# Gated rotary attention layer with an FP8-rounded output projection

A Trainium2 kernel in raw Bass, and a series of changes to it. Each change is traced through the code, then its result is given.

The 32 sequences are handled as eight groups of `GB` = 4, each `T` = 368 columns wide. Every engine runs the same software pipeline through `steps`, in which step k works mainly on different stages of groups k-1 to k+3; steps 1 to 4 run in a `Fori` loop and the rest are unrolled, with Vector ending in `last_steps`. PE does the products and transposes, ACT the Silu and PSUM copies, Pool the rotary products, powers and most of the second normalisation, and Vector the statistics, gates and residual joins. Many buffers exist twice, most of them chosen by `par`, and counting semaphores such as `yn_ready`, `yt_ready` and `yT_ready` order the engines. After the steps the normalised output in `yT` is scaled, rounded to the FP8 grid, multiplied by `wq`, added to the kept residual and stored.

## The inputs

The reference program's inputs, by name, type and shape:

~~~text
x: float32 [32, 750, 8]
L0_tok_W: float32 [128, 128]
L0_tok_b: float32 [128]
L0_attn_ln_g: float32 [1]
L0_attn_uv_w: float32 [640, 128]
L0_attn_uv_b: float32 [640]
L0_attn_gamma: float32 [2, 128]
L0_attn_beta: float32 [2, 128]
L0_attn_w_bias: float32 [255]
L0_attn_o_w: float32 [128, 256]
L0_attn_o_b: float32 [128]
L0_ffn_weight: float32 [128, 128]
~~~

## The kernel

This version passes the check below. Parts that the changes do not touch are left out, as marked.

~~~python
import numpy as np
import concourse.bass as bass
import concourse.mybir as mybir
from concourse.alu_op_type import AluOpType as ALU
from contextlib import ExitStack
F32 = mybir.dt.float32
F32R = mybir.dt.float32r
BF16 = mybir.dt.bfloat16
I32 = mybir.dt.int32
ACT = mybir.ActivationFunctionType
AX = mybir.AxisListType.X
SEQS, FRAMES, CHANNELS = 32, 750, 8
PATCH, STRIDE = 16, 8
S = (FRAMES - PATCH) // STRIDE + 1
D = 128
E = 256
GB = 4
G = SEQS // GB
T = GB * S
TILE = (0, 128, T - 128)
NT = len(TILE)
REPEAT = 2 * 128 - TILE[2]
EPS = 1e-5
FP8_MAX = 448.0
EXPONENT_BITS = 0x7F800000
LEAST_EXPONENT = 2.0 ** -6
ROUNDER = 1.5 * 2.0 ** 20
ROUND_LEAST = ROUNDER * LEAST_EXPONENT
BY_ACT = 2
(C_BU0, C_BU1, C_BBASE, C_GQ, C_GK, C_BQ, C_BK, C_GQS, C_GKS, C_BQS, C_BKS, C_LNG, C_BBASES) = range(13)
NCOL = 13
R_B, R_OB, R_VB, NROW = 0, D, 2 * D, 2 * D + E
FILL = (5, 6, 6, 10)
FOLD = 32
K_ID, K_COS, K_SIN, NCONST = 0, D, D + S, D + 2 * S
def build(nc, patches, tok_w, uv_t, o_t, ffn_w, cols, rows, bias_t, consts, out):
    ctx = ExitStack()
    with ctx:
        def sb(name, shape, dt=F32):
            return ctx.enter_context(nc.sbuf_tensor(name, shape, dt))
        def sem(name):
            return ctx.enter_context(nc.semaphore(name))
# ... lines 43 to 53 left out
        row2 = sb("row2", [2, NROW], F32R)
        obias = sb("obias", [128, D])
        row1 = sb("row1", [1, D])
        ones2 = sb("ones2", [2, 128], F32R)
        zeros = sb("zeros", [128, 512], BF16)
        tq = sb("tq", [128, S])
        tk = sb("tk", [128, S])
        expo = sb("expo", [128, 2 * NT])
        warm = sb("warm", [128, 2])
        least = sb("least", [128, 1])
        ident = con[:, K_ID:K_ID + 128]
        xT = [sb(f"xT{p}", [D, T]) for p in (0, 1)]
        xn = [sb(f"xn{p}", [128, NT, D]) for p in (0, 1)]
        xnTh = [sb(f"xnTh{p}", [D, T], F32R) for p in (0, 1)]
        xnTl = [sb(f"xnTl{p}", [D, T], F32R) for p in (0, 1)]
        base = [sb(f"base{p}", [D, T]) for p in (0, 1)]
        bswp = [sb(f"bswp{p}", [D, T]) for p in (0, 1)]
        pcos = [sb(f"pcos{p}", [D, T]) for p in (0, 1)]
        psin = [sb(f"psin{p}", [D, T]) for p in (0, 1)]
# ... lines 73 to 77 left out
        prod = [sb(f"prod{p}", [128, 2, T]) for p in (0, 1)]
        yn = [sb(f"yn{p}", [128, NT, D]) for p in (0, 1)]
        ssum = sb("ssum", [S, T])
        hcur = [sb(f"hcur{p}", [128, NT * D]) for p in (0, 1)]
        bn1, bn2 = sb("bn1", [128, NT, 6]), sb("bn2", [128, NT, 6])
        mv1, mv2 = sb("mv1", [128, NT, 2]), sb("mv2", [128, NT, 2])
        guard = sb("guard", [128, NT])
        powin1, powin2 = sb("powin1", [128, 2 * NT]), sb("powin2", [128, NT])
        rr1, rr2 = sb("rr1", [128, 2 * NT]), sb("rr2", [128, NT])
        nmr2 = sb("nmr2", [128, NT])
        ra1 = [sb(f"ra1{p}", [128, NT]) for p in (0, 1)]
        nmra = [sb(f"nmra{p}", [128, NT]) for p in (0, 1)]
        rxg = sb("rxg", [128, NT])
        nmrx = sb("nmrx", [128, NT])
        h2 = sb("h2", [128, G * NT * D])
        yT = sb("yT", [D, G * T])
        amax = sb("amax", [128, G + 1])
        wmag = sb("wmag", [128, 8])
        xmag = sb("xmag", [128, 8])
        wexp = sb("wexp", [128, D], I32)
        wrnd = sb("wrnd", [128, 3, D])
        wq = sb("wq", [128, D], BF16)
        expn = [sb(f"expn{p}", [128, 2 * T], I32) for p in (0, 1)]
        magic = [sb(f"magic{p}", [128, 2 * T]) for p in (0, 1)]
        summed = [sb(f"summed{p}", [128, 2 * T]) for p in (0, 1)]
        yq = [sb(f"yq{p}", [128, 2 * T], BF16) for p in (0, 1)]
        zz = [sb(f"zz{p}", [128, NT * D]) for p in (0, 1)]
        bank = [ctx.enter_context(nc.psum_tensor(f"bank{i}", [128, 512], F32)) for i in range(8)]
        h_ps, tr_ps, ring, kv_ps, so_ps = (bank[0], bank[4]), bank[1], bank[2:4], bank[5:7], bank[7]
        ffn_ps = [ring, kv_ps]
        x_in = [sem(f"x_in{p}") for p in (0, 1)]
        tokw_in, uv_in, wo_in = sem("tokw_in"), sem("uv_in"), sem("wo_in")
        row_in, col_in, con_in, bias_in, ffnw_in = (sem(n) for n in ("row_in", "col_in", "con_in", "bias_in", "ffnw_in"))
        swapped = [sem(f"swapped{p}") for p in (0, 1)]
        setup, rows_ready, wq_ready = sem("setup"), sem("rows_ready"), sem("wq_ready")
        expo_ready, ones_ready, parts_ready = sem("expo_ready"), sem("ones_ready"), sem("parts_ready")
        half_scaled, obias_in, biased_ready = sem("half_scaled"), sem("obias_in"), sem("biased_ready")
        wswp_ready, swp_ready, swp_silu = sem("wswp_ready"), sem("swp_ready"), sem("swp_silu")
        wexp_ready, row1_in = sem("wexp_ready"), sem("row1_in")
        pow0_ready, resid_ready = sem("pow0_ready"), sem("resid_ready")
        zeros_ready, rest_ready, sum1_ready = sem("zeros_ready"), sem("rest_ready"), sem("sum1_ready")
        warm_ready, wuvh_ready, wuvl_ready = sem("warm_ready"), sem("wuvh_ready"), sem("wuvl_ready")
        wmax_part, wmax_all, xmax_part, xmax_all = (sem(n) for n in ("wmax_part", "wmax_all", "xmax_part", "xmax_all"))
        h_ready, xt_ready, ring_ready, qk_ready, kv_ready, o_ready, yt_ready, ffn_ready = (
            sem(n) for n in ("h_ready", "xt_ready", "ring_ready", "qk_ready", "kv_ready", "o_ready", "yt_ready", "ffn_ready"))
        res_ready, xn_ready, xnT_ready, silu_done, yT_ready, xs_ready, z_ready = (
            sem(n) for n in ("res_ready", "xn_ready", "xnT_ready", "silu_done", "yT_ready", "xs_ready",
                             "z_ready"))
        cos_ready, p_ready, pow1_ready, pow2_ready, kern_ready, yn_ready, out_ready = (
            sem(n) for n in ("cos_ready", "p_ready", "pow1_ready", "pow2_ready", "kern_ready", "yn_ready", "out_ready"))
        (raw1, mean1, guard1, powin1_ready, gain_ready, scale_ready, raw2, mean2, powin2_ready, offset2_ready,
         prod_ready, half_ready, rope_ready, h2_ready, h2_kept, sum_ready, low_ready, q_exp, q_magic, q_sum, yq_ready, scales_ready,
         out_scale_ready) = (
            sem(n) for n in ("raw1", "mean1", "guard1", "powin1_ready", "gain_ready", "scale_ready", "raw2", "mean2",
                             "powin2_ready", "offset2_ready", "prod_ready", "half_ready", "rope_ready", "h2_ready",
                             "h2_kept", "sum_ready", "low_ready", "q_exp", "q_magic", "q_sum", "yq_ready",
                             "scales_ready", "out_scale_ready"))
        yn_rest_ready = sem("yn_rest_ready")
        amax_ready, last_ready = sem("amax_ready"), sem("last_ready")
        out_done = sem("out_done")
        block = ctx.enter_context(nc.Block())
        class Group:
            def __init__(self, half, c):
                self.half, self.c = half, c
                self.par = c % 2
                self.n = 2 * half + c
                self.pair = half + c // 2
            def __add__(self, d):
                return Group(self.half, self.c + d)
            def there(self):
                return not isinstance(self.n, int) or 0 <= self.n < G
            def first(self):
                return isinstance(self.n, int) and self.n == 0
            def late(self):
                return isinstance(self.n, int) and self.n >= G - 3
            def last(self):
                return isinstance(self.n, int) and self.n == G - 1
        def wait(eng, s, value):
            if not isinstance(value, int) or value > 0:
                eng.wait_ge(s, value)
        def wait_apart(eng, s, value, passed, count):
            if not isinstance(value, int):
                eng.wait_ge(passed, count)
            wait(eng, s, value)
        FIRST, LOOP_FROM, LOOP_TO = -3, 1, 5
        def steps(eng, step, to=G):
            for k in range(FIRST, LOOP_FROM):
                step(Group(0, k))
            with eng.Fori(0, (LOOP_TO - LOOP_FROM) // 2) as i:
                step(Group(i, LOOP_FROM))
                step(Group(i, LOOP_FROM + 1))
            for k in range(LOOP_TO, to + 1):
                step(Group(0, k))
        def scores_bank(g):
            return h_ps[(g.n + 1) % 2] if g.late() else so_ps
        def store_tiles(eng, n):
            rows_of = h2[:, bass.ts(n, NT * D)].rearrange("p (j d) -> p j d", j=NT)
            eng.dma_start(out[n * T:n * T + 256, :].rearrange("(j p) d -> p j d", p=128),
                          rows_of[:, 0:2, :]).then_inc(out_done, 16)
        def store_ends(eng, q):
            rows_of = h2[:, bass.ts(q, 2 * NT * D)].rearrange("p (g j d) -> p g j d", g=2, j=NT)
            to = out[bass.ts(q, 2 * T), :].rearrange("(g t) d -> g t d", g=2)
            eng.dma_start(to[:, 256:T, :].rearrange("g t d -> t g d"), rows_of[REPEAT:128, :, 2, :]).then_inc(out_done, 16)
        def per_batch(ap, b):
            return ap[:, b * S:(b + 1) * S]
        def by_seq(ap):
            return ap.rearrange("p (b s) -> p b s", b=GB)
        def every_seq(ap, n=128):
            return ap.unsqueeze(1).to_broadcast([n, GB, S])
        @block.sync
        def _(sp):
            def load_x(g):
                sp.dma_start(xT[g.par][:, :], patches[:, bass.ts(g.n, T)]).then_inc(x_in[g.par], 16)
# ... lines 191 to 201 left out
            def step(k):
                g = k + 3
                if g.there() and g.c >= 2:
                    wait(sp, h_ready, g.n - 1)
                    load_x(g)
                g = k + 1
                if g.there() and not g.last():
                    wait(sp, silu_done, 5 * g.n + 1)
                    for lo, hi in ((0, 64), (64, 0)):
                        sp.dma_start(bswp[g.par][lo:lo + 64, :], base[g.par][hi:hi + 64, :]).then_inc(swapped[g.par], 16)
# ... lines 212 to 219 left out
        def _(pe):
            mm = nc.tensor.matmul
            def ring_use(g, j):
                wait(pe, silu_done, 5 * g.n + j - 1)
                return ring[(g.c + j) % 2]
            def split_product(to, w, x, first, last):
                mm(to, w[0], x[0], start=first, stop=False)
                mm(to, w[1], x[0], start=False, stop=False)
                return mm(to, w[0], x[1], start=False, stop=last)
            def project_features(g, j, lo):
                ps = ring_use(g, j)
                w = wuvh[:, lo:lo + 128], wuvl[:, lo:lo + 128]
                split_product(ps[:, 0:T], w, (xnTh[g.par][:, :], xnTl[g.par][:, :]), True, True).then_inc(ring_ready, 1)
            def keep_clock(bank_, times):
                for _ in range(times):
                    mm(bank_[:, :], zeros[:, 0:128], zeros[:, :], start=True, stop=True)
            pe.wait_ge(zeros_ready, 1)
            keep_clock(kv_ps[1], FILL[0])
            def scores(g):
                if g.there():
                    if g.late():
                        pe.wait_ge(res_ready, min(g.n + 2, G))
                    else:
                        wait(pe, h2_ready, g.n)
                    wait(pe, rope_ready, 2 * (g.n + 1))
                    for b in range(GB):
                        last = mm(per_batch(scores_bank(g)[0:S, :], b), per_batch(kT[g.par], b), per_batch(qT[g.par], b),
                                  start=True, stop=True)
                    last.then_inc(qk_ready, 1)
            def transpose_output(g):
                if g.there():
                    if g.last():
                        keep_clock(kv_ps[1], FILL[3])
                        pe.wait_ge(yn_rest_ready, 1)
                    wait(pe, yn_ready, g.n + 1)
                    if (g + 3).there():
                        wait(pe, low_ready, g.n + 4)
                    else:
                        wait(pe, low_ready, G)
                        wait(pe, yT_ready, g.n)
                    for j, t0 in enumerate(TILE):
                        last = nc.tensor.transpose(tr_ps[:, t0:t0 + 128], yn[g.par][:, j, :], ident)
                    last.then_inc(yt_ready, 1)
            def step(k):
                g = k + 1
                if g.there():
                    if g.c == 0:
                        pe.wait_ge(wuvl_ready, 1)
                    wait(pe, low_ready, g.n + 1)
                    project_features(g, 0, 2 * E)
                if g.last():
                    pe.wait_ge(wswp_ready, 1)
# ... lines 272 to 311 left out
                if g.there():
                    if g.c == 0:
                        keep_clock(kv_ps[1], FILL[1])
                        pe.wait_ge(con_in, 16)
                    wait(pe, xn_ready, g.n + 1)
                    for j, t0 in enumerate(TILE):
                        last = nc.tensor.transpose(tr_ps[:, t0:t0 + 128], xn[g.par][:, j, :], ident)
                    last.then_inc(xt_ready, 1)
                    if g.c == 0:
                        keep_clock(kv_ps[1], FILL[2])
                g = k
                if g.there():
                    wait(pe, silu_done, 5 * g.n + 3)
                    wait(pe, prod_ready, 2 * g.n)
                    wait(pe, kern_ready, g.n + 1)
                    for c in range(2):
                        for b in range(GB):
                            last = mm(per_batch(kv_ps[c], b), vv[g.par][:, b, c * 128:(c + 1) * 128],
                                      per_batch(kern[g.par], b), start=True, stop=True)
                        last.then_inc(kv_ready, 1)
                if k.last():
                    transpose_output(k + -2)
                g = k + 1
                if g.last():
                    scores(g)
                if g.there():
                    for c in range(2):
                        project_features(g, 3 + c, c * 128)
                g = k
                if g.there():
                    if g.c == 0:
                        pe.wait_ge(wo_in, 16)
                    wait(pe, kern_ready, g.n + 1)
                    if g.late():
                        pe.wait_ge(h2_ready, g.n)
                    for c in range(2):
                        wait(pe, prod_ready, 2 * g.n + c + 1)
                        for j, t0 in enumerate(TILE):
                            last = mm(so_ps[:, j * D:(j + 1) * D], prod[g.par][:, c, t0:t0 + 128], wo[:, c, :],
                                      start=(j == 0 and c == 0), stop=(j == NT - 1 and c == 1))
                    last.then_inc(o_ready, 1)
                if not (k + 1).last():
                    transpose_output(k + -1)
            steps(pe, step)
            pe.wait_ge(wq_ready, 1)
            for q in range(G // 2):
                wait(pe, z_ready, 2 * (q - 1))
                pe.wait_ge(yq_ready, q + 1)
                for g in range(2):
                    if g == 1 and q == G // 2 - 1:
                        pe.wait_ge(yq_ready, q + 2)
                    for j, t0 in enumerate(TILE):
                        last = mm(ffn_ps[q % 2][g][:, j * D:(j + 1) * D], yq[q % 2][:, g * T + t0:g * T + t0 + 128],
                                  wq[:, :], start=True, stop=True)
                    last.then_inc(ffn_ready, 1)
        @block.scalar
        def _(act):
            run = nc.scalar.activation
            act.dma_start(row1[:, :], rows[0:D * FOLD // NROW, :].rearrange("a b -> (a b)").unsqueeze(0)).then_inc(row1_in, 16)
            act.dma_start(wtok[:, :], tok_w).then_inc(tokw_in, 16)
            act.wait_ge(warm_ready, 1)
            run(warm[:, 1:2], warm[:, 0:1], ACT.Silu)
            act.wait_ge(uv_in, 16)
            run(wuvh[:, :], wuv[:, :], ACT.Copy).then_inc(wuvh_ready, 1)
            def silu(g, j, to, src, **kw):
                wait(act, ring_ready, 5 * g.n + j + 1)
                run(to, src, ACT.Silu, **kw).then_inc(silu_done, 1)
            def swap_weights():
                for part, w in enumerate((wuvh, wuvl)):
                    for lo, hi in ((0, D // 2), (D // 2, 0)):
                        last = run(wswp[:, part, lo:lo + D // 2], w[:, 2 * E + hi:2 * E + hi + D // 2], ACT.Copy)
                last.then_inc(wswp_ready, 1)
            def transposed_output(g):
                if g.there():
                    wait(act, yt_ready, g.n + 1)
                    run(yT[:, bass.ts(g.n, T)], tr_ps[:, 0:T], ACT.Copy).then_inc(yT_ready, 1)
            def step(k):
                g = k + 1
                if g.there():
                    if g.c == 0:
                        act.wait_ge(col_in, 16)
                    wait(act, p_ready, g.n - 1)
                    silu(g, 0, base[g.par][:, :], ring[g.c % 2][:, 0:T], bias=col[:, C_BBASE:C_BBASE + 1])
                if g.last():
                    act.wait_ge(swp_ready, 1)
                    run(bswp[g.par][:, :], scores_bank(g)[:, 0:T], ACT.Silu,
                        bias=col[:, C_BBASES:C_BBASES + 1]).then_inc(swp_silu, 1)
                    transposed_output(k + -2)
                g = k + 2
                if g.there():
                    wait(act, scale_ready, g.n + 1)
                    wait(act, xt_ready, g.n - 1)
                    for j in range(NT):
                        last = run(xn[g.par][:, j, :], h_ps[g.par][:, j * D:(j + 1) * D], ACT.Identity,
                                   scale=rxg[:, j:j + 1], bias=nmrx[:, j:j + 1])
                    last.then_inc(xn_ready, 1)
                g = k + -1
                if g.there() and (g + 2).there():
                    wait(act, h2_ready, g.n + 1)
                    run(h2[:, bass.ts(g.n, NT * D)], hcur[g.par][:, :], ACT.Copy).then_inc(h2_kept, 1)
                g = k + 1
                if g.there():
                    wait(act, kv_ready, 2 * (g.n - 1))
                    for half in range(2):
                        silu(g, 1 + half, vv[g.par][:, 2 * half:2 * half + 2, :],
                             ring[(g.c + 1 + half) % 2][0:S, :].rearrange("p (b e) -> p b e", b=2))
                if isinstance(k.n, int) and k.n == LOOP_TO:
                    swap_weights()
                g = k + 2
                if g.there():
                    wait(act, xt_ready, g.n + 1)
                    run(xnTh[g.par][:, :], tr_ps[:, 0:T], ACT.Copy).then_inc(xnT_ready, 1)
                g = k + 1
                if g.there():
                    wait(act, prod_ready, 2 * (g.n - 1))
                    for c in range(2):
                        silu(g, 3 + c, uT[g.par][:, c, :], ring[(g.c + 3 + c) % 2][:, 0:T],
                             bias=col[:, C_BU0 + c:C_BU0 + c + 1])
                g = k + 2
                if g.there():
                    wait(act, resid_ready, g.n + 1)
                    for j in range(NT):
                        last = run(h2[:, bass.ds(g.n * (NT * D) + j * D, D)], h_ps[g.par][:, j * D:(j + 1) * D],
                                   ACT.Identity, scale=ra1[g.par][:, j:j + 1], bias=nmra[g.par][:, j:j + 1])
                    last.then_inc(res_ready, 1)
                g = k + -1
                if k.last() or g.last():
                    wait(act, offset2_ready, g.n + 1)
                    for j in range(NT - 1 if g.last() else 0, NT):
                        last = run(yn[g.par][:, j, :], hcur[g.par][:, j * D:(j + 1) * D], ACT.Identity,
                                   scale=rr2[:, j:j + 1], bias=nmr2[:, j:j + 1])
                    last.then_inc(yn_rest_ready if g.last() else yn_ready, 1)
                if not (k + 2).last():
                    transposed_output(k + -1)
            steps(act, step)
            act.wait_ge(yT_ready, G)
            act.wait_ge(scales_ready, 1)
            def scale_in(q):
                y = yT[:, T:2 * T] if q == 0 else yT[:, bass.ts(q, 2 * T)]
                run(y, y, ACT.Copy, scale=xmag[:, 2:3]).then_inc(xs_ready, 1)
            def scale_out(q):
                for g in range(2):
                    n = 2 * q + g
                    act.wait_ge(ffn_ready, n + 1)
                    wait(act, out_ready, n - 1)
                    run(zz[g][:, :], ffn_ps[q % 2][g][:, 0:NT * D], ACT.Copy, scale=xmag[:, 4:5]).then_inc(z_ready, 1)
            def rounder(q):
                act.wait_ge(q_exp, q + 1)
                run(magic[q % 2][:, :], expn[q % 2][:, :].bitcast(F32), ACT.Relu, scale=ROUNDER,
                    bias=least[:, :]).then_inc(rest_ready, 1)
            for q in range(G // 2):
                scale_in(q)
            act.wait_ge(out_scale_ready, 1)
            act.wait_ge(yq_ready, 1)
            rounder(2)
            scale_out(0)
            act.wait_ge(yq_ready, 2)
            rounder(3)
            scale_out(1)
            scale_out(2)
            for n in (G - 2, G - 1):
                act.wait_ge(last_ready, n - (G - 2) + 1)
                store_tiles(act, n)
            store_ends(act, G // 2 - 1)
        @block.gpsimd
        def _(pool):
            nc.gpsimd.memset(warm[:, :], 0.0).then_inc(warm_ready, 1)
            nc.gpsimd.memset(expo[:, :], -0.5).then_inc(expo_ready, 1)
            pool.wait_ge(parts_ready, 1)
            for i in range(2):
                pool.dma_start(row2[i:i + 1, :], rowp[:, i, :]).then_inc(rows_ready, 16)
            pool.wait_ge(expo_ready, 1)
            pool.wait_ge(wuvh_ready, 1)
            nc.gpsimd.tensor_tensor(wuvl[:, :], wuv[:, :], wuvh[:, :].bitcast(F32), ALU.subtract).then_inc(wuvl_ready, 1)
            pool.wait_ge(con_in, 16)
            def cosines(g):
                if g.there():
                    wait(pool, silu_done, 5 * g.n + 1)
                    wait(pool, rope_ready, 2 * (g.n - 1))
                    nc.gpsimd.tensor_tensor(by_seq(pcos[g.par][:, :]), by_seq(base[g.par][:, :]),
                                            every_seq(con[:, K_COS:K_COS + S]), ALU.mult).then_inc(cos_ready, 1)
            def sines(g):
                if g.there():
                    if g.last():
                        pool.wait_ge(swp_silu, 1)
                    else:
                        wait(pool, swapped[g.par], 32 * (g.pair + 1))
                    nc.gpsimd.tensor_tensor(by_seq(psin[g.par][:, :]), by_seq(bswp[g.par][:, :]),
                                            every_seq(con[:, K_SIN:K_SIN + S]), ALU.mult).then_inc(p_ready, 1)
            def output_bias(g):
                if g.there():
                    if g.c == 0:
                        pool.wait_ge(obias_in, 16)
                    wait(pool, res_ready, g.n + 1)
                    h = h2[:, bass.ts(g.n, NT * D)].rearrange("p (j d) -> p j d", j=NT)
                    nc.gpsimd.tensor_tensor(h, h, obias[:, :].unsqueeze(1).to_broadcast([128, NT, D]),
                                            ALU.add).then_inc(biased_ready, 1)
            def second_powers(g):
                if g.there():
                    wait(pool, powin2_ready, g.n + 1)
                    if g.late():
                        pool.wait_ge(yn_ready, g.n)
                    nc.gpsimd.tensor_tensor(rr2[:, :], powin2[:, :], expo[:, 0:NT], ALU.pow).then_inc(pow2_ready, 1)
            def second_output(g):
                if g.there():
                    wait_apart(pool, offset2_ready, g.n + 1, con_in, 16)
                    for j in range(NT):
                        last = nc.gpsimd.tensor_scalar(yn[g.par][:, j, :], hcur[g.par][:, j * D:(j + 1) * D],
                                                       rr2[:, j:j + 1], nmr2[:, j:j + 1], ALU.mult, ALU.add)
                    last.then_inc(yn_ready, 1)
            def first_powers(g):
                if g.there():
                    wait(pool, powin1_ready, g.n + 1)
                    if g.first():
                        nc.gpsimd.tensor_tensor(rr1[:, NT:], powin1[:, NT:], expo[:, NT:], ALU.pow).then_inc(pow0_ready, 1)
                        nc.gpsimd.tensor_tensor(rr1[:, 0:NT], powin1[:, 0:NT], expo[:, 0:NT], ALU.pow).then_inc(pow1_ready, 1)
                    else:
                        nc.gpsimd.tensor_tensor(rr1[:, :], powin1[:, :], expo[:, :], ALU.pow).then_inc(pow1_ready, 1)
            def step(k):
                cosines(k + 1)
                if (k + 1).last():
                    sines(k + 1)
                    output_bias(k)
                    output_bias(k + 1)
                    second_powers(k + -1)
                else:
                    if not k.last():
                        output_bias(k)
                    second_powers(k + -1)
                    sines(k + 1)
                if k.there() and not k.last():
                    second_output(k + -1)
                first_powers(k + 3)
                if k.first():
                    pool.wait_ge(wmax_part, 1)
                    nc.gpsimd.partition_all_reduce(wmag[:, 1:2], wmag[:, 0:1], 128,
                                                   bass.bass_isa.ReduceOp.max).then_inc(wmax_all, 1)
            steps(pool, step)
            pool.wait_ge(xmax_part, 1)
            nc.gpsimd.partition_all_reduce(xmag[:, 1:2], xmag[:, 0:1], 128, bass.bass_isa.ReduceOp.max).then_inc(xmax_all, 1)
            pool.wait_ge(q_magic, 2)
            nc.gpsimd.tensor_tensor(summed[1][:, :], yT[:, bass.ts(1, 2 * T)], magic[1][:, :], ALU.add).then_inc(sum1_ready, 1)
            pool.wait_ge(h2_kept, G - 2)
            for n in range(G - 2):
                pool.wait_ge(z_ready, n + 1)
                h = h2[:, bass.ts(n, NT * D)]
                nc.gpsimd.tensor_tensor(h, zz[n % 2][:, :], h, ALU.add).then_inc(out_ready, 1)
        @block.vector
        def _(dve):
            v = nc.vector
            done = [0]
            def link(ins):
                done[0] += 1
                ins.then_inc(setup, 1)
                dve.wait_ge(setup, done[0])
# ... lines 567 to 573 left out
            def ropes_of_beta():
                dve.wait_ge(col_in, 16)
                for t, b, bs in ((tq, C_BQ, C_BQS), (tk, C_BK, C_BKS)):
                    link(v.tensor_scalar(t[:, :], con[:, K_COS:K_COS + S], col[:, b:b + 1], None, ALU.mult))
                    link(v.scalar_tensor_tensor(t[:, :], con[:, K_SIN:K_SIN + S], col[:, bs:bs + 1], t[:, :],
                                                ALU.mult, ALU.add))
            def weight_maximum():
                dve.wait_ge(ffnw_in, 16)
                v.tensor_reduce(wmag[:, 0:1], wffn[:, :], AX, ALU.max, apply_absolute_value=True).then_inc(wmax_part, 1)
            def weight_scale():
                dve.wait_ge(wmax_all, 1)
                link(v.tensor_scalar(wmag[:, 5:6], wmag[:, 1:2], 1e-12, None, ALU.max))
                link(v.reciprocal(wmag[:, 6:7], wmag[:, 5:6]))
                link(v.tensor_scalar(wmag[:, 2:3], wmag[:, 6:7], FP8_MAX, None, ALU.mult))
                v.reciprocal(wmag[:, 3:4], wmag[:, 2:3])
            def scale_weight():
                link(v.tensor_scalar(wrnd[:, 0, :], wffn[:, :], wmag[:, 2:3], FP8_MAX, ALU.mult, ALU.min))
                v.tensor_scalar(wexp[:, :], wrnd[:, 0, :].bitcast(I32), EXPONENT_BITS, None,
                                ALU.bitwise_and).then_inc(wexp_ready, 1)
            def quantise_weight():
                dve.wait_ge(wexp_ready, 1)
                link(v.tensor_scalar(wrnd[:, 1, :], wexp[:, :].bitcast(F32), LEAST_EXPONENT, ROUNDER, ALU.max, ALU.mult))
                link(v.tensor_tensor(wrnd[:, 2, :], wrnd[:, 0, :], wrnd[:, 1, :], ALU.add))
                v.tensor_tensor(wq[:, :], wrnd[:, 2, :], wrnd[:, 1, :], ALU.subtract).then_inc(wq_ready, 1)
            def residual_gain(g):
                v.tensor_scalar(ra1[g.par][:, :], rr1[:, 0:NT], 1.0, None, ALU.add)
                v.scalar_tensor_tensor(nmra[g.par][:, :], mv1[:, :, 0], -1.0, rr1[:, 0:NT], ALU.mult, ALU.mult).then_inc(resid_ready, 1)
            def gate(g, c):
                if g.there():
                    wait(dve, silu_done, 5 * g.n + 5)
                    wait(dve, kv_ready, 2 * g.n + c + 1)
                    v.scalar_tensor_tensor(prod[g.par][:, c, :], kv_ps[c][:, 0:T], 1.0 / D, uT[g.par][:, c, :],
                                           ALU.mult, ALU.mult).then_inc(prod_ready, 1)
            def rotate(g, c):
                if g.there():
                    wait(dve, cos_ready, g.n + 1)
                    to, t, gg = ((qT, tq, C_GQ), (kT, tk, C_GK))[c]
                    v.scalar_tensor_tensor(by_seq(to[g.par][:, :]), by_seq(pcos[g.par][:, :]), col[:, gg:gg + 1],
                                           every_seq(t[:, :]), ALU.mult, ALU.add).then_inc(half_ready, 1)
            def rotate_rest(g):
                if g.there():
                    wait(dve, p_ready, g.n + 1)
                    for c, (to, gs) in enumerate(((qT, C_GQS), (kT, C_GKS))):
                        wait(dve, half_ready, 2 * g.n + c + 1)
                        v.scalar_tensor_tensor(to[g.par][:, :], psin[g.par][:, :], col[:, gs:gs + 1],
                                               to[g.par][:, :], ALU.mult, ALU.add).then_inc(rope_ready, 1)
            def join(g):
                if g.there():
                    wait(dve, biased_ready, g.n + 1)
                    wait(dve, o_ready, g.n + 1)
                    v.tensor_tensor(hcur[g.par][:, :], so_ps[:, 0:NT * D], h2[:, bass.ts(g.n, NT * D)],
                                    ALU.add).then_inc(h2_ready, 1)
            def second_statistics(g):
                if g.there():
                    wait(dve, h2_ready, g.n + 1)
                    for j in range(NT):
                        last = v.bn_stats(bn2[:, j, :], hcur[g.par][:, j * D:(j + 1) * D])
                    last.then_inc(raw2, 1)
            def second_means(g):
                if g.there():
                    wait_apart(dve, raw2, g.n + 1, con_in, 16)
                    for j in range(NT):
                        last = v.bn_aggr(mv2[:, j, :], bn2[:, j, :])
                    last.then_inc(mean2, 1)
            def second_variances(g):
                if g.there():
                    wait(dve, mean2, g.n + 1)
                    v.tensor_scalar(powin2[:, :], mv2[:, :, 1], EPS, None, ALU.add).then_inc(powin2_ready, 1)
            def second_offset(g):
                if g.there():
                    wait(dve, pow2_ready, g.n + 1)
                    v.scalar_tensor_tensor(nmr2[:, :], mv2[:, :, 0], -1.0, rr2[:, :],
                                           ALU.mult, ALU.mult).then_inc(offset2_ready, 1)
                    if not (g + 1).there():
                        wait(dve, offset2_ready, g.n + 1)
                        for j in range(NT - 1):
                            last = v.tensor_scalar(yn[g.par][:, j, :], hcur[g.par][:, j * D:(j + 1) * D],
                                                   rr2[:, j:j + 1], nmr2[:, j:j + 1], ALU.mult, ALU.add)
                        last.then_inc(yn_ready, 1)
            def largest(g):
                if g.there():
                    wait(dve, yn_ready, g.n + 1)
                    if g.last():
                        dve.wait_ge(yn_rest_ready, 1)
                    v.tensor_reduce(amax[:, bass.ds(g.n, 1)], yn[g.par][:, :, :].rearrange("p j d -> p (j d)"), AX,
                                    ALU.max, apply_absolute_value=True).then_inc(amax_ready, 1)
            def scores_with_bias(g):
                if g.there():
                    if g.c == 0:
                        dve.wait_ge(bias_in, 16)
                    wait(dve, qk_ready, g.n + 1)
                    v.tensor_tensor(by_seq(ssum[:, :]), by_seq(scores_bank(g)[0:S, 0:T]), every_seq(biasT[:, :], S),
                                    ALU.add).then_inc(sum_ready, 1)
            def relu_squared(g):
                if g.there():
                    wait(dve, sum_ready, g.n + 1)
                    v.scalar_tensor_tensor(kern[g.par][:, :], ssum[:, :], 0.0, ssum[:, :],
                                           ALU.max, ALU.mult).then_inc(kern_ready, 1)
# ... lines 672 to 686 left out
            def first_statistics(g):
                if g.there():
                    wait(dve, h_ready, g.n + 1)
                    for j in range(NT):
                        last = v.bn_stats(bn1[:, j, :], h_ps[g.par][:, j * D:(j + 1) * D])
                    last.then_inc(raw1, 1)
            def first_means(g):
                if g.there():
                    wait_apart(dve, raw1, g.n + 1, con_in, 16)
                    for j in range(NT):
                        last = v.bn_aggr(mv1[:, j, :], bn1[:, j, :])
                    last.then_inc(mean1, 1)
# ... lines 699 to 706 left out
            def low_bits(g):
                if g.there():
                    wait(dve, xnT_ready, g.n + 1)
                    v.tensor_tensor(xnTl[g.par][:, :], tr_ps[:, 0:T], xnTh[g.par][:, :].bitcast(F32),
                                    ALU.subtract).then_inc(low_ready, 1)
            def step(k):
                join(k + -1)
                gains(k + 2)
                second_statistics(k + -1)
                scores_with_bias(k)
                if (k + 1).last():
                    relu_squared(k)
                    rotate(k + 1, 0)
                    rotate(k + 1, 1)
                    rotate_rest(k + 1)
                    second_means(k + -1)
                    second_variances(k + -1)
                    gate(k, 0)
                    return
                second_means(k + -1)
                relu_squared(k)
                second_variances(k + -1)
                first_statistics(k + 3)
                rotate(k + 1, 0)
                first_means(k + 3)
                second_offset(k + -1)
                first_variances(k + 3)
                gate(k, 0)
                if isinstance(k.n, int) and k.n == LOOP_TO:
                    weight_scale()
                    scale_weight()
                rotate(k + 1, 1)
                gate(k, 1)
                low_bits(k + 2)
                rotate_rest(k + 1)
                largest(k + -1)
                if isinstance(k.n, int) and k.n == FIRST:
                    ropes_of_beta()
                if isinstance(k.n, int) and k.n == -1:
                    weight_maximum()
            def last_steps():
                k = Group(0, G - 1)
                scores_with_bias(k)
                gate(k + -1, 1)
                relu_squared(k)
                second_offset(k + -2)
                quantise_weight()
                join(k + -1)
                second_statistics(k + -1)
                gate(k, 0)
                gate(k, 1)
                second_means(k + -1)
                second_variances(k + -1)
                join(k)
                second_offset(k + -1)
                second_statistics(k)
                second_means(k)
                second_variances(k)
                largest(k + -2)
                largest(k + -1)
                second_offset(k)
                largest(k)
            steps(dve, step, G - 2)
            last_steps()
# ... lines 771 to 780 left out
            def exponents(q):
                dve.wait_ge(xs_ready, q + 1)
                v.tensor_scalar(expn[q % 2][:, :], yT[:, bass.ts(q, 2 * T)].bitcast(I32), EXPONENT_BITS, None,
                                ALU.bitwise_and).then_inc(q_exp, 1)
            def rounders(q):
                dve.wait_ge(q_exp, q + 1)
                v.tensor_scalar(magic[q % 2][:, :], expn[q % 2][:, :].bitcast(F32), LEAST_EXPONENT, ROUNDER,
                                ALU.max, ALU.mult).then_inc(q_magic, 1)
# ... lines 789 to 797 left out
            def differences(q, lo, hi):
                lacks = 0.0 if q < BY_ACT else ROUND_LEAST
                v.scalar_tensor_tensor(yq[q % 2][:, lo:hi], summed[q % 2][:, lo:hi], lacks, magic[q % 2][:, lo:hi],
                                       ALU.subtract, ALU.subtract).then_inc(yq_ready, 1)
# ... lines 802 to 822 left out
            for g in range(2):
# ... lines 824 to 827 left out
                v.scalar_tensor_tensor(h2[:, bass.ts(n, NT * D)], ffn_ps[(G // 2 - 1) % 2][g][:, 0:NT * D],
                                       xmag[:, 4:5], hcur[n % 2][:, :], ALU.mult, ALU.add).then_inc(last_ready, 1)
def shape_constants():
    half = D // 2
    frequency = (10000.0 ** (np.arange(half) / half)).astype(np.float32)
    angle = (np.arange(S, dtype=np.float32)[None, :] * frequency[:, None]).astype(np.float64)
    cos, sin = np.cos(angle).astype(np.float32), np.sin(angle).astype(np.float32)
    return np.concatenate([np.eye(128, dtype=np.float32), np.concatenate([cos, cos]),
                           np.concatenate([-sin, sin])], axis=1)
def kernel(x, L0_tok_W, L0_tok_b, L0_attn_ln_g, L0_attn_uv_w, L0_attn_uv_b, L0_attn_gamma, L0_attn_beta,
# ... lines 838 to 864 left out
    args = [nc.dram_tensor(k, t.shape, F32, kind="ExternalInput").ap() for k, t in arrays.items()]
    out = nc.dram_tensor("out", (SEQS * S, D), F32, kind="ExternalOutput").ap()
# ... lines 867 to 870 left out
~~~

## The check

Each version is built for the chip and then run in the instruction-level simulator with its race detector on. The run must end, and the outputs must be finite and agree with the reference within bounds. A version can fail by a data race (a PSUM bank conflict among them), a semaphore race, a deadlock, NaN or inf, wrong values, a read of memory that it has not written, or a refusal by the build. The simulator fills memory that was never written with NaN and refuses most reads of bytes that still belong to an earlier tile.

## Change 1, to the kernel above

~~~diff
--- before.py
+++ after.py
@@ -350,8 +350,17 @@
                             last = mm(so_ps[:, j * D:(j + 1) * D], prod[g.par][:, c, t0:t0 + 128], wo[:, c, :],
                                       start=(j == 0 and c == 0), stop=(j == NT - 1 and c == 1))
                     last.then_inc(o_ready, 1)
-                if not (k + 1).last():
-                    transpose_output(k + -1)
+                g = k + -1
+                if g.there():
+                    wait(pe, yn_ready, g.n + 1)
+                    if (g + 3).there():
+                        wait(pe, low_ready, g.n + 4)
+                    else:
+                        wait(pe, low_ready, G)
+                        wait(pe, yT_ready, g.n)
+                    for j, t0 in enumerate(TILE):
+                        last = nc.tensor.transpose(tr_ps[:, t0:t0 + 128], yn[g.par][:, j, :], ident)
+                    last.then_inc(yt_ready, 1)
             steps(pe, step)
             pe.wait_ge(wq_ready, 1)
             for q in range(G // 2):
@@ -750,15 +759,16 @@
                 gate(k + -1, 1)
                 relu_squared(k)
                 second_offset(k + -2)
-                quantise_weight()
+                scale_weight()
                 join(k + -1)
                 second_statistics(k + -1)
                 gate(k, 0)
-                gate(k, 1)
                 second_means(k + -1)
                 second_variances(k + -1)
+                gate(k, 1)
+                quantise_weight()
+                second_offset(k + -1)
                 join(k)
-                second_offset(k + -1)
                 second_statistics(k)
                 second_means(k)
                 second_variances(k)
~~~

The change replaces the PE's closing `transpose_output` call with an inline copy that runs for every group without the `yn_rest_ready` wait, and in `last_steps` calls `scale_weight` and reorders the final work. Two things are to be checked: whether each group is transposed into `tr_ps` once, with one `yt_ready` increment, and whether the last group's transposes start only after all tiles of `yn` are written.

The inline copy stands at the end of every PE step with `g = k + -1`, so steps 1 to 8 transpose groups 0 to 7. The lines `if k.last():` and `transpose_output(k + -2)` in the middle of step 7 are untouched, and they transpose group 5 again after the end of step 6 has done it. Both passes wait for `yn_ready` 6, `low_ready` 8 and `yT_ready` 5.

The first pass raises `yt_ready` to 6 and so releases ACT's `transposed_output(5)`, which reads `tr_ps[:, 0:T]`. That read would raise `yT_ready` to 6, but the second pass asks for 5, already reached. Its transposes write `bank[1]` with no order against ACT's read, and the Trainium skill's page "PSUM — Partial Sum Buffer" calls that pairing in one bank and quadrant a collision.

`yn_ready` reaches 8 when Vector has written `range(NT - 1)` tiles of group 7. ACT writes the third under `yn_rest_ready`, which the inline copy omits. That second race lies in step 8, so the collision in step 7 comes first.

Verdict: it fails with a data race.

Result: the version failed with a data race.

~~~text
PsumBankConflict: PSUM bank conflict (core 0): Activation READ(bank1) and the earlier PE WRITE(bank1) both use PSUM bank 1, partitions 0-31, and nothing orders them: the earlier instruction is PE instruction #419 and engine Activation is only synchronized with PE instructions through #408. Two engines may not access one 2048-byte PSUM bank within the same 32-partition quadrant at the same time, reads included and whether or not their bytes overlap (here partitions 0-127 on PE and 0-127 on Activation): the bank is one single-ported RAM per partition and the hardware does not arbitrate. On trn2 the NEFF runs to completion and NRT reports TRAINIUM_NC_ERROR_TYPE_PSUM_COLLISION (NRT_EXEC_COMPLETED_WITH_ERR, code 1004), a colliding read can return corrupted data and a colliding Activation or DVE write is mostly dropped; measured for every pairing of a PE write, an Activation read or write and a DVE read or write in one block, clean across quadrants and across banks. Order the two with a semaphore wait, or put them on different banks. (neuron-cc's scheduler fences such pairs, in a pass concourse does not run; Tile serializes the accesses to each PSUM bank.)
[cut]
~~~

## Change 2, to the kernel above

This one passes the check and is taken as given; some later changes start from it.

~~~diff
--- before.py
+++ after.py
@@ -30,7 +30,7 @@
 (C_BU0, C_BU1, C_BBASE, C_GQ, C_GK, C_BQ, C_BK, C_GQS, C_GKS, C_BQS, C_BKS, C_LNG, C_BBASES) = range(13)
 NCOL = 13
 R_B, R_OB, R_VB, NROW = 0, D, 2 * D, 2 * D + E
-FILL = (5, 6, 6, 10)
+FILL = (5, 6, 6)
 FOLD = 32
 K_ID, K_COS, K_SIN, NCONST = 0, D, D + S, D + 2 * S
 def build(nc, patches, tok_w, uv_t, o_t, ffn_w, cols, rows, bias_t, consts, out):
@@ -132,7 +132,6 @@
                              "powin2_ready", "offset2_ready", "prod_ready", "half_ready", "rope_ready", "h2_ready",
                              "h2_kept", "sum_ready", "low_ready", "q_exp", "q_magic", "q_sum", "yq_ready",
                              "scales_ready", "out_scale_ready"))
-        yn_rest_ready = sem("yn_rest_ready")
         amax_ready, last_ready = sem("amax_ready"), sem("last_ready")
         out_done = sem("out_done")
         block = ctx.enter_context(nc.Block())
@@ -248,9 +247,6 @@
                     last.then_inc(qk_ready, 1)
             def transpose_output(g):
                 if g.there():
-                    if g.last():
-                        keep_clock(kv_ps[1], FILL[3])
-                        pe.wait_ge(yn_rest_ready, 1)
                     wait(pe, yn_ready, g.n + 1)
                     if (g + 3).there():
                         wait(pe, low_ready, g.n + 4)
@@ -434,13 +430,6 @@
                         last = run(h2[:, bass.ds(g.n * (NT * D) + j * D, D)], h_ps[g.par][:, j * D:(j + 1) * D],
                                    ACT.Identity, scale=ra1[g.par][:, j:j + 1], bias=nmra[g.par][:, j:j + 1])
                     last.then_inc(res_ready, 1)
-                g = k + -1
-                if k.last() or g.last():
-                    wait(act, offset2_ready, g.n + 1)
-                    for j in range(NT - 1 if g.last() else 0, NT):
-                        last = run(yn[g.par][:, j, :], hcur[g.par][:, j * D:(j + 1) * D], ACT.Identity,
-                                   scale=rr2[:, j:j + 1], bias=nmr2[:, j:j + 1])
-                    last.then_inc(yn_rest_ready if g.last() else yn_ready, 1)
                 if not (k + 2).last():
                     transposed_output(k + -1)
             steps(act, step)
@@ -539,7 +528,7 @@
                         output_bias(k)
                     second_powers(k + -1)
                     sines(k + 1)
-                if k.there() and not k.last():
+                if k.there():
                     second_output(k + -1)
                 first_powers(k + 3)
                 if k.first():
@@ -646,15 +635,13 @@
                                            ALU.mult, ALU.mult).then_inc(offset2_ready, 1)
                     if not (g + 1).there():
                         wait(dve, offset2_ready, g.n + 1)
-                        for j in range(NT - 1):
+                        for j in range(NT):
                             last = v.tensor_scalar(yn[g.par][:, j, :], hcur[g.par][:, j * D:(j + 1) * D],
                                                    rr2[:, j:j + 1], nmr2[:, j:j + 1], ALU.mult, ALU.add)
                         last.then_inc(yn_ready, 1)
             def largest(g):
                 if g.there():
                     wait(dve, yn_ready, g.n + 1)
-                    if g.last():
-                        dve.wait_ge(yn_rest_ready, 1)
                     v.tensor_reduce(amax[:, bass.ds(g.n, 1)], yn[g.par][:, :, :].rearrange("p j d -> p (j d)"), AX,
                                     ALU.max, apply_absolute_value=True).then_inc(amax_ready, 1)
             def scores_with_bias(g):
@@ -734,7 +721,6 @@
                 gate(k, 0)
                 if isinstance(k.n, int) and k.n == LOOP_TO:
                     weight_scale()
-                    scale_weight()
                 rotate(k + 1, 1)
                 gate(k, 1)
                 low_bits(k + 2)
@@ -750,15 +736,16 @@
                 gate(k + -1, 1)
                 relu_squared(k)
                 second_offset(k + -2)
-                quantise_weight()
+                scale_weight()
                 join(k + -1)
                 second_statistics(k + -1)
                 gate(k, 0)
-                gate(k, 1)
                 second_means(k + -1)
                 second_variances(k + -1)
+                gate(k, 1)
+                quantise_weight()
+                second_offset(k + -1)
                 join(k)
-                second_offset(k + -1)
                 second_statistics(k)
                 second_means(k)
                 second_variances(k)
~~~

## Change 3, on top of change 2

~~~diff
--- before.py
+++ after.py
@@ -245,17 +245,6 @@
                         last = mm(per_batch(scores_bank(g)[0:S, :], b), per_batch(kT[g.par], b), per_batch(qT[g.par], b),
                                   start=True, stop=True)
                     last.then_inc(qk_ready, 1)
-            def transpose_output(g):
-                if g.there():
-                    wait(pe, yn_ready, g.n + 1)
-                    if (g + 3).there():
-                        wait(pe, low_ready, g.n + 4)
-                    else:
-                        wait(pe, low_ready, G)
-                        wait(pe, yT_ready, g.n)
-                    for j, t0 in enumerate(TILE):
-                        last = nc.tensor.transpose(tr_ps[:, t0:t0 + 128], yn[g.par][:, j, :], ident)
-                    last.then_inc(yt_ready, 1)
             def step(k):
                 g = k + 1
                 if g.there():
@@ -325,8 +314,6 @@
                             last = mm(per_batch(kv_ps[c], b), vv[g.par][:, b, c * 128:(c + 1) * 128],
                                       per_batch(kern[g.par], b), start=True, stop=True)
                         last.then_inc(kv_ready, 1)
-                if k.last():
-                    transpose_output(k + -2)
                 g = k + 1
                 if g.last():
                     scores(g)
@@ -346,8 +333,17 @@
                             last = mm(so_ps[:, j * D:(j + 1) * D], prod[g.par][:, c, t0:t0 + 128], wo[:, c, :],
                                       start=(j == 0 and c == 0), stop=(j == NT - 1 and c == 1))
                     last.then_inc(o_ready, 1)
-                if not (k + 1).last():
-                    transpose_output(k + -1)
+                g = k + -1
+                if g.there():
+                    wait(pe, yn_ready, g.n + 1)
+                    if (g + 3).there():
+                        wait(pe, low_ready, g.n + 4)
+                    else:
+                        wait(pe, low_ready, G)
+                        wait(pe, yT_ready, g.n)
+                    for j, t0 in enumerate(TILE):
+                        last = nc.tensor.transpose(tr_ps[:, t0:t0 + 128], yn[g.par][:, j, :], ident)
+                    last.then_inc(yt_ready, 1)
             steps(pe, step)
             pe.wait_ge(wq_ready, 1)
             for q in range(G // 2):
@@ -498,8 +494,8 @@
             def second_powers(g):
                 if g.there():
                     wait(pool, powin2_ready, g.n + 1)
-                    if g.late():
-                        pool.wait_ge(yn_ready, g.n)
+                    if g.last():
+                        pool.wait_ge(yn_ready, G - 1)
                     nc.gpsimd.tensor_tensor(rr2[:, :], powin2[:, :], expo[:, 0:NT], ALU.pow).then_inc(pow2_ready, 1)
             def second_output(g):
                 if g.there():
@@ -521,11 +517,9 @@
                 if (k + 1).last():
                     sines(k + 1)
                     output_bias(k)
-                    output_bias(k + 1)
                     second_powers(k + -1)
                 else:
-                    if not k.last():
-                        output_bias(k)
+                    output_bias(k)
                     second_powers(k + -1)
                     sines(k + 1)
                 if k.there():
~~~

The change inlines the PE's output transpose at the end of every step, narrows the `yn_ready` wait in `second_powers` to the last group, and gives each Pool step one `output_bias`. Two things are to be checked: whether the transpose of group G-3 waits only for work that can finish without later PE instructions, and whether `rr2` is rewritten for groups G-3 and G-2 only after its readers finish.

Group 5 is now transposed at the end of PE step 6, behind that step's `scores(g)` for group 7 and its `kv_ready` and `o_ready` products for group 6. It waits for `low_ready` 8, from Vector step 5, for `yT_ready` 5, from ACT's read of group 4, and for `yn_ready` 6, from `second_output(5)`. That output needs `second_offset(5)` in `last_steps`. Ahead of it stand `scores_with_bias(k)`, needing `qk_ready` 8, and `gate(k + -1, 1)`, needing `kv_ready` 14. PE makes both counts earlier in step 6, so no wait leads to step 7.

`rr2` is rewritten for group 5 in Pool step 6 and for group 6 in step 7, each time one step after the previous group's `second_output` was issued. Vector's read ended before `offset2_ready` released that output. `nmr2` is next written behind the `pow2_ready` increment of that rewrite, so after the output too. `output_bias` runs once for each k from 0 to 7, so `biased_ready` still reaches 8 for `join(k)`.

Verdict: it passes the check.

Result: the version passed the check.

## Change 4, on top of change 3

~~~diff
--- before.py
+++ after.py
@@ -494,8 +494,8 @@
             def second_powers(g):
                 if g.there():
                     wait(pool, powin2_ready, g.n + 1)
-                    if g.last():
-                        pool.wait_ge(yn_ready, G - 1)
+                    if g.late():
+                        pool.wait_ge(yn_ready, g.n)
                     nc.gpsimd.tensor_tensor(rr2[:, :], powin2[:, :], expo[:, 0:NT], ALU.pow).then_inc(pow2_ready, 1)
             def second_output(g):
                 if g.there():
~~~

The change makes `second_powers` wait for `yn_ready` at `g.n` for each of the last three groups, instead of for the last group alone. Two things are to be checked: whether Pool issues `second_output` of the preceding group before each such wait, so that `yn_ready` can reach the value, and whether `rr2` is overwritten only after every reader of the preceding group's values is done.

In a Pool step, `second_powers(k + -1)` is issued before `second_output(k + -1)`. So `second_powers(g)` runs in step g + 1, while `second_output` of group g - 1 ran in step g. The late groups are 5, 6 and 7, and they wait for `yn_ready` 5, 6 and 7 in steps 6, 7 and 8. The outputs of groups 4, 5 and 6, which bring the count there, are issued in steps 5, 6 and 7.

Each of those outputs waits for `offset2_ready` 5, 6 or 7. Vector raises these in step 5 and twice in `last_steps`, from `pow2_ready` counts of the same group, which Pool made before the output. The chain goes back through the groups and never reaches the waiting one.

The readers of the preceding group's `rr2` are Vector's `second_offset` and the three `tensor_scalar` instructions of `second_output`. Vector's read is complete when `offset2_ready` releases the output. The `yn_ready` increment sits on the third `tensor_scalar`, and each Q7 core takes its instructions in order, so all reads are done before `ALU.pow` writes `rr2`.

Verdict: it passes the check.

Result: the version passed the check.

## Change 5, to the kernel above

~~~diff
--- before.py
+++ after.py
@@ -750,15 +750,16 @@
                 gate(k + -1, 1)
                 relu_squared(k)
                 second_offset(k + -2)
-                quantise_weight()
+                scale_weight()
                 join(k + -1)
                 second_statistics(k + -1)
                 gate(k, 0)
-                gate(k, 1)
                 second_means(k + -1)
                 second_variances(k + -1)
+                gate(k, 1)
+                quantise_weight()
+                second_offset(k + -1)
                 join(k)
-                second_offset(k + -1)
                 second_statistics(k)
                 second_means(k)
                 second_variances(k)
~~~

The change calls `scale_weight` in `last_steps` while keeping its call at `LOOP_TO`, and moves `quantise_weight`, `gate(k, 1)` and `second_offset(k + -1)` to new positions. Two things are to be checked: whether the `wexp_ready` wait in `quantise_weight` covers the latest write of `wexp`, and whether `second_offset(k + -1)` ahead of `join(k)` waits only for a `pow2_ready` increment that does not depend on that join.

The call at `LOOP_TO` brings `wexp_ready` to 1 in Vector step 5, and the second call brings it to 2. `dve.wait_ge(wexp_ready, 1)` is met by the first write and does not cover the second. The second write and `quantise_weight`'s read are both on Vector, with `join(k + -1)`, the statistics of group 6 and both gates between them. The Trainium skill's page "VectorE: DVE Perf Modes" says that one intervening op removes a stale same-engine read. `second_means(k + -1)` also waits for `raw2` 7, which a Vector instruction later than that write raises. Both calls also compute from the same `wffn` and `wmag[:, 2:3]`, so the bytes are equal.

`second_offset(k + -1)` is for group 6 and waits for `pow2_ready` 7. Pool's `second_powers(6)` needs `powin2_ready` 7, from `second_variances(k + -1)` earlier in `last_steps`, and `yn_ready` 6, from `second_output(5)`, fed by `second_offset(k + -2)`, also earlier. Pool's `output_bias(7)` before it waits for `res_ready` 8, from ACT step 5. None of these comes from `join(k)`. That join needs `o_ready` 8, hence `prod_ready` 16, and both gates of group 7 stand ahead of it.

Verdict: it passes the check.

Result: the version passed the check.

## Change 6, on top of change 2

~~~diff
--- before.py
+++ after.py
@@ -325,8 +325,6 @@
                             last = mm(per_batch(kv_ps[c], b), vv[g.par][:, b, c * 128:(c + 1) * 128],
                                       per_batch(kern[g.par], b), start=True, stop=True)
                         last.then_inc(kv_ready, 1)
-                if k.last():
-                    transpose_output(k + -2)
                 g = k + 1
                 if g.last():
                     scores(g)
~~~

The change removes the PE's `transpose_output(k + -2)` call from the last group's step and leaves the conditional call at the end of `step` as it was. Two things are to be checked: whether `join` of the last group still overwrites `hcur` only after `second_output` of group G-3, and whether the remaining call transposes every group, so that `yt_ready` and `yT_ready` reach the awaited values.

`join(k)` in `last_steps` writes `hcur[1]`, which `second_output(5)` reads. The removed call made PE wait for `yn_ready` 6 ahead of the product that raises `o_ready` to 8. Another order remains: `second_offset(k + -1)` stands before `join(k)` and waits for `pow2_ready` 7, and Pool's `second_powers(6)`, a late group, first waits for `yn_ready` 6. The overwrite stays ordered.

The remaining call is under `if not (k + 1).last():`, which is false for k = 6, the step whose `k + -1` is group 5. Steps 1 to 5 transpose groups 0 to 4, so `yt_ready` is 5 when PE reaches the end of step 7. There `transpose_output(6)` finds `(g + 3).there()` false and waits for `yT_ready` 6.

ACT has raised `yT_ready` five times, the fifth for group 4 in its step 6. Its next one is `transposed_output(5)` at the end of that step, which waits for `yt_ready` 6. The sixth increment belongs to the transposes that PE holds behind `yT_ready`. Each engine waits for the other, and the kernel deadlocks.

Verdict: it deadlocks.

Result: the version deadlocked.

~~~text
DeadlockException: Deadlock detected!
simulate(): machine quiescent with 22 timeline(s) still parked — deadlock:
  core 0 I-1139: parked on SemWait { wait: SyncWait { sync_type: semaphore, id: 178, ant_name: Some("q_magic"), wait_mode: sem_ge_imm, wait_value: Some(2), wait_reg: None }, receive_overhead_ns: 35 }
  core 0 I-1141: parked on DeviceAcquire { device: Engine { engine: Pool, component: WAIT_STAGE }, role: OTHER, parts: DeviceParts { mask: 65535, mode: 0 } }
  core 0 I-119: parked on SemWait { wait: SyncWait { sync_type: semaphore, id: 159, ant_name: Some("out_ready"), wait_mode: sem_ge_imm, wait_value: Some(1), wait_reg: None }, receive_overhead_ns: 0 }
[cut]
~~~
